# A change to a kernel

A Trainium2 kernel in raw Bass. Each change is traced through the code before it is run; then its result is given, and at the end why.

## The inputs

From the reference program:

~~~python
kernel_name = 'mk_metaformer_d1_conv_nchw512_r2_ff7dfa'
~~~

The reference program's inputs, by name, type and shape:

~~~text
x: float32 [4, 256, 32, 32]
L0_conv_gn_gamma: float32 [256]
L0_conv_gn_beta: float32 [256]
L0_conv_qkv_w: float32 [768, 256, 16]
L0_conv_qkv_b: float32 [768]
L0_conv_proj_w: float32 [256, 256, 5]
L0_conv_proj_b: float32 [256]
~~~

## The kernel

This version passes the check below. Parts that the changes do not touch are left out, as marked.

~~~python
from contextlib import ExitStack
import concourse.bass as bass
from concourse import mybir
F32 = mybir.dt.float32
F16 = mybir.dt.float16
I32 = mybir.dt.int32
ALU = mybir.AluOpType
ACT = mybir.ActivationFunctionType
X = mybir.AxisListType.X
ABSMAX = bass.bass_isa.ReduceOp.absmax
P = 128
NB, T, C = 4, 1024, 256
CT = C // P
HALF = T // 2
TAPS, PTAPS = 16, 5
PH_TAPS = TAPS // 2
SUM_TAPS = 2
SUMS = CT * PH_TAPS // SUM_TAPS
PARTS = SUMS + 4
PAIRS, TILES = 2, 3
STEPS = PAIRS * NB
D = 64
UNITS = 16
SLOTS = 18
SEQW = HALF + PH_TAPS
HW = HALF + 2
LEFT = 4
EXP23 = float(1 << 23)
PROB_BITS = 13
WK, UK, QK, PK = 13, 13, 14, 14
def build(nc, x_tok, w_qkv, b_qkv, gamma, beta, w_proj, b_proj, ident_in, group_in, ramp_in, out_tok):
    with ExitStack() as ctx:
        def sb(name, shape, dt):
            return ctx.enter_context(nc.sbuf_tensor(name, shape, dt))
        def ps(name, shape):
            return ctx.enter_context(nc.psum_tensor(name, shape, F32))
        def sem(name):
            return ctx.enter_context(nc.semaphore(name))
        W = sb("W", [P, TILES, 2, CT, 3, PH_TAPS, P], F16)
        U = sb("U", [P, 2, CT, NB, 3, SEQW], F16)
# ... lines 41 to 47 left out
        eo = arena[:, 0:CT * 2 * SEQW].rearrange("p (c r w) -> p c r w", c=CT, r=2)
        diff = arena[:, CT * 2 * SEQW:2 * CT * 2 * SEQW].rearrange("p (d c w) -> p d c w", d=2, c=CT)
        vT = sb("vT", [P, 8, 2, P], F16)
        hbuf = sb("hbuf", [P, 2, HALF], F32)
        wsum = sb("wsum", [P, 2, SUM_TAPS, P], F32)
        H = [sb(f"H{p}", [P, 2, NB, 2, HW], F16) for p in range(PAIRS)]
        xs = H[0][:, :, :, :, :].rearrange("p a b r w -> p (a b r w)")[:, 0:8192].bitcast(F32) \
            .rearrange("p (n i c) -> p n i c", n=2, i=8)
        wst = H[1][:, :, :, :, :].rearrange("p a b r w -> p (a b r w)")[:, 0:8192].bitcast(F32) \
# ... lines 57 to 59 left out
        ln = sb("ln", [P, NB, 8, 2], F32)
        st = sb("st", [P, 8, 6], F32)
        gs = sb("gs", [P, CT, 4], F32)
        gn = sb("gn", [P, CT, 4], F32)
# ... lines 64 to 67 left out
        am = sb("am", [P, 8], F32)
# ... lines 69 to 71 left out
        wsc = sb("wsc", [P, 2, 6], F32)
# ... lines 73 to 79 left out
        Uf = U[:, :, :, :, :, :].rearrange("p a b c d e -> p (a b c d e)")
        PWN = PAIRS * PTAPS * C
        pws = Wf[:, 0:2 * PWN].bitcast(F32)
        pw = Wf[:, 2 * PWN:4 * PWN].rearrange("p (l a k o) -> p l a k o", l=2, a=PAIRS, k=PTAPS)
        x1, zz, ob = (Wf[:, 4 * PWN + q * 8192:4 * PWN + (q + 1) * 8192].bitcast(F32)
                      .rearrange("p (n i c) -> p n i c", n=2, i=8) for q in range(3))
        xf = Uf[:, 0:8192].bitcast(F32).rearrange("p (n i c) -> p n i c", n=2, i=8)
        base = Uf[:, 8192:16384].bitcast(F32).rearrange("p (n i c) -> p n i c", n=2, i=8)
        pbb = Uf[:, 16384:16896].bitcast(F32)
        hot = Uf[:, 16896:17152].bitcast(F32).rearrange("p (i k) -> p i k", i=8)
        tail = Uf[:, 17152:17152 + 512].bitcast(F32).rearrange("p (f i) -> p f i", i=8)
        taili = Uf[:, 17664:17664 + 256].bitcast(I32).rearrange("p (f i) -> p f i", i=8)
        ramp = sb("ramp_sb", [P, 2, 16], F32)
        alpha = sb("alpha", [P, STEPS], F32)
        nmr = sb("nmr", [P, NB, 8], F32)
        pwsc = sb("pwsc", [P, 2], F32)
# ... lines 96 to 99 left out
        names = """par_in pads x_in0 x_in1 z_done zT_done gstat_done gmm_done ab_done eo_done diff_done uhi_done
            ulo_done ln_sq ln_var gn_var gn_sq ws_in0 ws_in1 wam_done war_done wsc_done wsum_done whi_done wlo_done
            bam_done bar_done conv_done m_done y0_done y1_done yam_done yar_done ysc_done
            s_done nb_done e_done pn_done t_done ph_done pl_done pv_done ht_done hs_done hh_done hl_done
            vt_done vh_done vl_done qk_hi qk_done pw_in pwam_done pwar_done pwsc_done pwhi_done pw_done
            xf_in0 xf_in1 xf_used zf_done nmr_done base_done pj_done pj_used f_var f_sq f_nm o_sum zz_done o_done out_sent0 out_sent1
            c_a c_b c_g c_m c_w c_u c_y c_s c_k c_x c_f c_p c_z""".split()
        S = {n: sem(n) for n in names}
        class Chain:
            def __init__(self, eng, name, run, per_run):
                self.eng, self.sem, self.start, self.per_run, self.n = eng, S[name], run * per_run, per_run, 0
            def done(self, ins):
                ins.then_inc(self.sem, 1)
                self.n += 1
            def wait(self):
                self.eng.wait_ge(self.sem, self.start + self.n)
            def step(self, ins):
                self.done(ins)
                self.wait()
            def end(self):
                assert self.n == self.per_run, (self.sem, self.n, self.per_run)
        def pow2(ch, src, k, scale, inverse):
            v = nc.vector
            ch.step(v.tensor_scalar(inverse, src, 1e-30, None, ALU.max))
            ch.step(v.tensor_scalar(bits[:, 0:1], inverse.bitcast(I32), 0x7F800000, None, ALU.bitwise_and))
            ch.done(v.tensor_scalar(scale.bitcast(I32), bits[:, 0:1], -1.0, (254 + k) * EXP23, ALU.mult, ALU.add))
            ch.step(v.tensor_scalar(inverse.bitcast(I32), bits[:, 0:1], 1.0, -k * EXP23, ALU.mult, ALU.add))
        def rstd(ch, eng, var, eps, out, sq_asked, sq_done, runs):
            v = nc.vector
            n = nt[:, 0, 0:var.shape[-1]]
            s = nt[:, 1, 0:var.shape[-1]]
            q = nt[:, 2, 0:var.shape[-1]]
            v.tensor_scalar(n, var, eps, None, ALU.add).then_inc(S[sq_asked], 1)
            eng.wait_ge(S[sq_done], runs)
            ch.step(v.reciprocal(q, s))
            ch.step(v.tensor_tensor(s, n, q, ALU.mult))
            ch.step(v.tensor_tensor(s, s, q, ALU.mult))
            ch.step(v.tensor_scalar(s, s, -0.5, 1.5, ALU.mult, ALU.add))
            ch.step(v.tensor_tensor(out, q, s, ALU.mult))
        EXTRA = {
            "start": {0: [("ln", 0), ("wmax", 0), ("wscale", 0), ("zT", 0), ("gn", 0), ("gmm", 0), ("wsum", 0),
                          ("split", 0), ("w0", 0), ("w1", 0)]},
            0: {0: [("wmax", 1)], 1: [("wscale", 1)], 2: [("wsum", 1)], 3: [("w0", 1)], 4: [("w1", 1)],
                5: [("ln", 1)], 6: [("zT", 1)], 7: [("wmax", 2), ("gn", 1)], 8: [("wscale", 2), ("gmm", 1), ("split", 1)],
                9: [("wsum", 2)], 10: [("w0", 2), ("w1", 2)], 11: [("ln", 2)], 12: [("zT", 2)],
                13: [("gn", 2), ("ln", 3)], 14: [("gmm", 2), ("split", 2)], 15: [("zT", 3)], 16: [("gn", 3)],
                17: [("gmm", 3), ("split", 3)]},
            3: {1: [("wmax", 3)], 2: [("wscale", 3)], 3: [("wsum", 3)], 5: [("w0", 3)], 7: [("w1", 3)],
                10: [("wmax", 4)], 11: [("wscale", 4)], 12: [("wsum", 4)], 14: [("w0", 4)], 15: [("w1", 4)]},
            4: {3: [("wmax", 5)], 4: [("wscale", 5)], 5: [("wsum", 5)], 6: [("w0", 5)], 7: [("w1", 5)],
                8: [("pads", 0)]},
        }
        LATE = {}
        def late(slot, kind, b, i=0):
            LATE.setdefault(slot, []).append((kind, b, i))
        late(0, "nmr", 0)
        late(1, "pw", 0)
        for b in range(NB):
            for i in range(8):
                q = 8 * b + i
                if i == 0:
                    late(2 + 5 * b, "base", b)
                late(3 + q * 15 // 24 if b < 3 else 18 + i // 2, "tile", b, i)
        for b in range(NB):
            for n, kind in enumerate(("stats", "norm", "sum", "find", "shift", "mark")):
                late(8 + 5 * b + n, kind, b)
        LAST = max(LATE) + 1
        def is_int(v):
            return isinstance(v, int)
        def wait(eng, name, value):
            if not (is_int(value) and value <= 0):
                eng.wait_ge(S[name], value)
        def pa(n, p):
            return p - 1 if is_int(n) and n % NB == 0 else p
        def ba(n, b):
            return (n - 1) % NB if is_int(n) else b - 1
        block = ctx.enter_context(nc.Block())
        @block.sync
        def _(sp):
            xv = x_tok.rearrange("b (j p r) c -> b p j (r c)", j=4, r=2)
            ov = out_tok.rearrange("b (j p r) c -> b p j (r c)", j=4, r=2)
            def load_x(b):
                if b >= 2:
                    sp.wait_ge(S["zT_done"], b - 1)
                sp.dma_start(xs[:, b % 2, :, :].rearrange("p (j r) c -> p j (r c)", r=2), xv[b]) \
                    .then_inc(S[f"x_in{b % 2}"], 16)
            def load_w(m):
                if m >= 1:
                    sp.wait_ge(S["wlo_done"], PARTS * m)
                for c in range(CT):
                    sp.dma_start(wst[:, c].rearrange("p s k o -> p (s k o)"), w_qkv[m, c]).then_inc(S[f"ws_in{c}"], 16)
            load_x(0)
            for dst, src in ((par[:, 0, :], gamma), (par[:, 1, :], beta), (qb[:, :], b_qkv), (ident[:, :], ident_in),
                             (group[:, :], group_in), (ramp[:, :, :].rearrange("p a b -> p (a b)"), ramp_in)):
                sp.dma_start(dst, src).then_inc(S["par_in"], 16)
            load_w(0)
            load_x(1)
# ... lines 197 to 199 left out
            load_x(3)
            for m in range(3, 6):
                load_w(m)
            sp.wait_ge(S["conv_done"], 9 * STEPS)
            sp.dma_start(pws, w_proj).then_inc(S["pw_in"], 16)
            sp.dma_start(pbb, b_proj.to_broadcast([P, C])).then_inc(S["pw_in"], 16)
            for b in range(NB):
                if b >= 2:
                    sp.wait_ge(S["base_done"], b - 1)
                sp.dma_start(xf[:, b % 2, :, :].rearrange("p (j r) c -> p j (r c)", r=2), xv[b]) \
                    .then_inc(S[f"xf_in{b % 2}"], 16)
            for b in range(NB):
                sp.wait_ge(S["o_done"], b + 1)
                sp.dma_start(ov[b], ob[:, b % 2, :, :].rearrange("p (j r) c -> p j (r c)", r=2)) \
                    .then_inc(S[f"out_sent{b % 2}"], 16)
            sp.wait_ge(S["out_sent0"], 32)
            sp.wait_ge(S["out_sent1"], 32)
        @block.gpsimd
        def _(pool):
            g = nc.gpsimd
            def extra(kind, k):
                if kind == "wscale":
                    pool.wait_ge(S["wam_done"], k + 1)
                    g.partition_all_reduce(amr[:, 0:1], am[:, 0:1], P, ABSMAX).then_inc(S["war_done"], 1)
                if kind == "wsum":
                    for h in range(SUMS):
                        c, t = h // (SUMS // CT), h % (SUMS // CT) * SUM_TAPS
                        wait(pool, "wlo_done", PARTS * k + h - 1 if h >= 2 else PARTS * (k - 1) + SUMS)
                        pool.wait_ge(S[f"ws_in{c}"], 16 * (k + 1))
                        g.tensor_tensor(wsum[:, h % 2], wst[:, c, 0, t:t + SUM_TAPS], wst[:, c, 1, t:t + SUM_TAPS],
                                        ALU.add).then_inc(S["wsum_done"], 1)
                if kind == "split":
                    pool.wait_ge(S["eo_done"], 4 * (k + 1))
                    wait(pool, "ulo_done", 3 * k)
                    for d in range(2):
                        g.tensor_tensor(diff[:, d, :, 0:SEQW - 1], eo[:, :, 1, d:d + SEQW - 1], eo[:, :, 0, 1:SEQW],
                                        ALU.subtract).then_inc(S["diff_done"], 1)
                if kind == "pads":
                    pool.wait_ge(S["wlo_done"], 6 * PARTS)
                    for p in range(PAIRS):
                        for e in (0, HW - 1):
                            g.memset(H[p][:, :, :, :, e:e + 1].rearrange("p a b r w -> p (a b r) w"), 0.0) \
                                .then_inc(S["pads"], 1)
            def amax(run):
                pool.wait_ge(S["yam_done"], run + 1)
                g.tensor_tensor(am[:, 6:7], am[:, 2:3], ramp[:, 1, 1:2], ALU.mult)
                pool.drain()
                g.partition_all_reduce(amr[:, 2:3], am[:, 6:7], P, ABSMAX).then_inc(S["yar_done"], 1)
            pool.wait_ge(S["bam_done"], 1)
            g.partition_all_reduce(amr[:, 1:2], am[:, 1:2], P, ABSMAX).then_inc(S["bar_done"], 1)
            g.memset(eo[:, :, :, 0:LEFT], 0.0).then_inc(S["pads"], 1)
            g.memset(eo[:, :, :, LEFT + HALF:SEQW], 0.0).then_inc(S["pads"], 1)
            for kind, k in EXTRA["start"][0]:
                extra(kind, k)
            def step(n, attn, more=None):
                for i in range(SLOTS):
                    for kind, k in EXTRA.get(more, {}).get(i, []):
                        extra(kind, k)
                    if attn and i == 0:
                        amax(3 * n - 1)
                    if i == 6:
                        amax(3 * n)
                    if i == 12:
                        amax(3 * n + 1)
# ... lines 264 to 271 left out
            for i in range(LAST):
                for kind, b, _ in LATE.get(i, []):
                    if kind == "pw":
                        pool.wait_ge(S["pwam_done"], 1)
                        g.partition_all_reduce(amr[:, 3:4], am[:, 3:4], P, ABSMAX).then_inc(S["pwar_done"], 1)
                    if kind == "base":
                        pool.wait_ge(S["pw_in"], 32)
                        pool.wait_ge(S["zf_done"], 8 * (b + 1))
                        g.tensor_tensor(base[:, b % 2], base[:, b % 2], xf[:, b % 2], ALU.add).then_inc(S["c_z"], 1)
                        pool.wait_ge(S["c_z"], b + 1)
                        g.tensor_tensor(base[:, b % 2], base[:, b % 2], pbb[:, :].rearrange("p (o c) -> p o c", o=1)
                                        .to_broadcast([P, 8, C]), ALU.add).then_inc(S["base_done"], 1)
                    if kind == "sum":
                        pool.wait_ge(S["zz_done"], 8 * (b + 1))
                        if b >= 2:
                            pool.wait_ge(S[f"out_sent{b % 2}"], 16)
                        g.tensor_tensor(ob[:, b % 2], x1[:, b % 2], zz[:, b % 2], ALU.add).then_inc(S["o_sum"], 1)
        @block.scalar
        def _(act):
            a = nc.scalar.activation
            def sqrt(asked, done, runs, width):
                act.wait_ge(S[asked], runs)
                a(nt[:, 1, 0:width], nt[:, 0, 0:width], ACT.Sqrt).then_inc(S[done], 1)
            def extra(kind, k):
                j = k % 3
                if kind == "ln":
                    sqrt("ln_var", "ln_sq", k + 1, 8)
                if kind == "gn":
                    sqrt("gn_var", "gn_sq", k + 1, CT)
                    act.wait_ge(S["ab_done"], k + 1)
                    act.wait_ge(S["pads"], 2)
                    wait(act, "ulo_done", 3 * k)
                    wait(act, "diff_done", 2 * k)
                    for c, src in ((0, psS), (1, psT)):
                        for r in range(2):
                            a(eo[:, c, r, LEFT:LEFT + HALF], src[:, r * HALF:(r + 1) * HALF], ACT.Identity,
                              bias=ab[:, c, 1:2], scale=ab[:, c, 0:1]).then_inc(S["eo_done"], 1)
                if kind == "split":
                    act.wait_ge(S["eo_done"], 4 * (k + 1))
                    a(U[:, 0, :, k, 0, 0:SEQW - 1], eo[:, :, 0, 1:SEQW], ACT.Copy).then_inc(S["uhi_done"], 1)
                    for d in range(2):
                        act.wait_ge(S["diff_done"], 2 * k + d + 1)
                        a(U[:, 0, :, k, 1 + d, 0:SEQW - 1], diff[:, d, :, 0:SEQW - 1], ACT.Copy) \
                            .then_inc(S["uhi_done"], 1)
                if kind in ("wsum", "w0", "w1"):
                    act.wait_ge(S["wsc_done"], k + 1)
                    if k >= 3:
                        act.wait_ge(S["conv_done"], 27 + 3 * j + 1 + ("wsum", "w0", "w1").index(kind))
                scale = wsc[:, 0, k:k + 1]
                if kind == "wsum":
                    for h in range(SUMS):
                        act.wait_ge(S["wsum_done"], SUMS * k + h + 1)
                        c, t = h // (SUMS // CT), h % (SUMS // CT) * SUM_TAPS
                        a(W[:, j, 0, c, 0, t:t + SUM_TAPS], wsum[:, h % 2], ACT.Copy, scale=scale) \
                            .then_inc(S["whi_done"], 1)
                if kind in ("w0", "w1"):
                    q = int(kind[1])
                    for c in range(CT):
                        a(W[:, j, 0, c, 1 + q], wst[:, c, q], ACT.Copy, scale=scale).then_inc(S["whi_done"], 1)
            def qk_hi(run, hd):
                act.wait_ge(S["ysc_done"], run + 1)
                a(stack[0:D, hd, 0, :], yqk[0:D, :], ACT.Copy, scale=ysc[0:D, 0:1]).then_inc(S["qk_hi"], 1)
                a(stack[D:P, hd, 1, :], yqk[D:P, :], ACT.Copy, scale=ysc[D:P, 0:1]).then_inc(S["qk_hi"], 1)
            def last_stage(kind, b):
                if kind == "pw":
                    act.wait_ge(S["pwsc_done"], 1)
                    a(pw[:, 0].rearrange("p a k o -> p (a k o)"), pws, ACT.Copy, scale=pwsc[:, 0:1]) \
                        .then_inc(S["pwhi_done"], 1)
                if kind == "base":
                    act.wait_ge(S["nmr_done"], 1)
                    act.wait_ge(S[f"xf_in{b % 2}"], 16 * (b // 2 + 1))
                    if b >= 2:
                        act.wait_ge(S["pj_used"], 8 * (b - 1))
                    for i in range(8):
                        a(base[:, b % 2, i, :], xf[:, b % 2, i, :], ACT.Identity, bias=nmr[:, b, i:i + 1],
                          scale=ln[:, b, i, 1:2]).then_inc(S["zf_done"], 1)
                if kind == "norm":
                    sqrt("f_var", "f_sq", b + 1, 8)
                    act.wait_ge(S["f_nm"], b + 1)
                    wait(act, "o_done", b - 1)
                    for i in range(8):
                        a(zz[:, b % 2, i, :], x1[:, b % 2, i, :], ACT.Identity, bias=nmr[:, b, i:i + 1],
                          scale=ln[:, b, i, 1:2]).then_inc(S["zz_done"], 1)
            def step(n, p, b, attn, conv, more=None):
                k = n - 1
                for i in range(SLOTS if conv else LAST):
                    for kind, e in EXTRA.get(more, {}).get(i, []):
                        extra(kind, e)
                    if attn and i == 0:
                        act.wait_ge(S["vt_done"], k + 1)
                        act.wait_ge(S["ysc_done"], 3 * k + 1)
                        vt = psT[:, :].rearrange("p (s h c) -> p s h c", s=8, h=2)
                        a(vT[:, :, 0, 0:D], vt[:, :, 0, :], ACT.Copy, scale=vscale[:, 0:1]).then_inc(S["vh_done"], 1)
                        a(vT[:, :, 1, D:P], vt[:, :, 1, :], ACT.Copy, scale=vscale[:, 0:1]).then_inc(S["vh_done"], 1)
                    if attn and 1 <= i <= UNITS:
                        u = i - 1
                        act.wait_ge(S["t_done"], 16 * k + u + 1)
                        if u >= 4:
                            act.wait_ge(S["pv_done"], 4 * k + u // 4)
                        a(probT[:, 0, :, u % 4 * P:(u % 4 + 1) * P], psT[:, :].rearrange("p (s t) -> p s t", s=8),
                          ACT.Copy).then_inc(S["ph_done"], 1)
                    if attn and i < UNITS:
                        u, hd = i, i // 8
                        act.wait_ge(S["nb_done"], 16 * k + u + 1)
                        if u:
                            act.wait_ge(S["t_done"], 16 * k + u)
                        a(prob, psS[:, :], ACT.Exp, bias=smx[:, 1:2], scale=esc[:, hd, 0:1],
                          accum_out=smx[:, 2:3]).then_inc(S["e_done"], 1)
                    if conv and i in (2, 8, 14):
                        j = i // 6
                        act.wait_ge(S["conv_done"], 9 * n + 3 * j + 1)
                        wait(act, "y1_done", 3 * n + j)
                        a(m_sb[:, :], bank[0][:, :], ACT.Identity, bias=qb[:, 3 * p + j:3 * p + j + 1],
                          scale=isc[:, 3 * p + j:3 * p + j + 1]).then_inc(S["m_done"], 1)
                    if attn and i == 1:
                        qk_hi(3 * k + 2, 1)
                    if conv and i == 13:
                        qk_hi(3 * n + 1, 0)
                    if attn and i in (5, 9, 13, 17):
                        gi = (i - 5) // 4
                        hd, r = gi // 2, gi % 2
                        R, O = D * hd, D * (1 - hd)
                        act.wait_ge(S["pv_done"], 4 * k + gi + 1)
                        a(hbuf[R:R + D, 0, :], psV[O:O + D, :], ACT.Copy, scale=2.0 ** -PROB_BITS) \
                            .then_inc(S["ht_done"], 1)
                        act.wait_ge(S["hs_done"], 4 * k + gi + 1)
                        a(H[pa(n, p)][R:R + D, 0, ba(n, b), r, 1:1 + HALF], hbuf[R:R + D, 1, :], ACT.Copy) \
                            .then_inc(S["hh_done"], 1)
                    if not conv:
                        for kind, e, _ in LATE.get(i, []):
                            last_stage(kind, e)
# ... lines 403 to 416 left out
            def fresh(b):
                if is_int(b):
                    return b
                pe.reg_mov(batch_reg, b)
                return pe.snap(batch_reg)
# ... lines 422 to 430 left out
            def group_mean(b):
                pe.wait_ge(S["gstat_done"], b + 1)
                mm(psV[:, 0:2 * CT], group[:, :], gs[:, :, 0:2].rearrange("p c k -> p k c"), start=True, stop=True) \
                    .then_inc(S["gmm_done"], 1)
            def project(b, i):
                q, (j, r) = 8 * b + i, (i // 2, i % 2)
                if i == 0:
                    pe.wait_ge(S["hl_done"], 4 * (NB + b + 1))
                if q == 0:
                    pe.wait_ge(S["pw_done"], 1)
                    pe.wait_ge(S["pads"], 6)
                if q < 3:
                    pe.wait_ge(S[("m_done", "y0_done", "y1_done")[q]], 3 * STEPS)
                else:
                    pe.wait_ge(S["pj_used"], q - 2)
                for p in range(PAIRS):
                    for t in range(PTAPS):
                        d = r + t - 2
                        col = 1 + d // 2 + j * P
                        for hl, wl in ((0, 0), (0, 1), (1, 0)):
                            last = mm(bank[q % 3][:, p * C:(p + 1) * C], H[p][:, hl, b, d % 2, col:col + P],
                                      pw[:, wl, p, t, :], start=(t == 0 and hl + wl == 0),
                                      stop=(t == PTAPS - 1 and hl == 1), skip_group_check=True)
                last.then_inc(S["pj_done"], 1)
# ... lines 455 to 538 left out
        def _(dve):
            v = nc.vector
            def layer_norm_stats(ch, src, dst):
                for i in range(8):
                    ch.done(v.bn_stats(st[:, i, :], src[:, i, :]))
                ch.wait()
                for i in range(8):
                    ch.done(v.bn_aggr(dst[:, i, :], st[:, i, :]))
                ch.wait()
            def layer_norm(b):
                ch = Chain(dve, "c_a", b, 21)
                dve.wait_ge(S[f"x_in{b % 2}"], 16 * (b // 2 + 1))
                layer_norm_stats(ch, xs[:, b % 2], ln[:, b])
                rstd(ch, dve, ln[:, b, :, 1], 1e-6, ln[:, b, :, 1], "ln_var", "ln_sq", b + 1)
                ch.end()
                for i in range(8):
                    v.tensor_scalar(xs[:, b % 2, i, :], xs[:, b % 2, i, :], ln[:, b, i, 0:1], ln[:, b, i, 1:2],
                                    ALU.subtract, ALU.mult).then_inc(S["z_done"], 1)
            def group_norm(b):
                ch = Chain(dve, "c_g", b, 19)
                dve.wait_ge(S["zT_done"], b + 1)
                for c, src in ((0, psS), (1, psT)):
                    for r in range(2):
                        ch.done(v.bn_stats(st[:, 2 * c + r, :], src[:, r * HALF:(r + 1) * HALF]))
                ch.wait()
                for c in range(CT):
                    ch.done(v.bn_aggr(gs[:, c, 0:2], st[:, 2 * c:2 * c + 2, :].rearrange("p a b -> p (a b)")))
                ch.wait()
                ch.step(v.tensor_tensor(gs[:, :, 2], gs[:, :, 0], gs[:, :, 0], ALU.mult))
                v.tensor_tensor(gs[:, :, 1], gs[:, :, 1], gs[:, :, 2], ALU.add).then_inc(S["gstat_done"], 1)
                dve.wait_ge(S["gmm_done"], b + 1)
                ch.step(v.tensor_copy(gn[:, :, 0:2].rearrange("p c k -> p k c"),
                                      psV[:, 0:2 * CT].rearrange("p (k c) -> p k c", k=2)))
                ch.step(v.tensor_tensor(gn[:, :, 2], gn[:, :, 0], gn[:, :, 0], ALU.mult))
                ch.step(v.tensor_tensor(gn[:, :, 3], gn[:, :, 1], gn[:, :, 2], ALU.subtract))
                rstd(ch, dve, gn[:, :, 3], 1e-5, gn[:, :, 1], "gn_var", "gn_sq", b + 1)
                ch.step(v.tensor_tensor(gn[:, :, 1], gn[:, :, 1], par[:, 0, :], ALU.mult))
                ch.step(v.tensor_tensor(gn[:, :, 2], gn[:, :, 0], gn[:, :, 1], ALU.mult))
                ch.step(v.tensor_tensor(gn[:, :, 2], par[:, 1, :], gn[:, :, 2], ALU.subtract))
                wait(dve, "eo_done", 4 * b)
                ch.done(v.tensor_scalar(ab[:, :, 0], gn[:, :, 1], usc[:, 0:1], None, ALU.mult))
                v.tensor_scalar(ab[:, :, 1], gn[:, :, 2], usc[:, 0:1], None, ALU.mult).then_inc(S["ab_done"], 1)
                ch.end()
            def split(b):
                for q in range(3):
                    dve.wait_ge(S["uhi_done"], 3 * b + q + 1)
                    if q:
                        dve.wait_ge(S["diff_done"], 2 * b + q)
                    src = eo[:, :, 0, 1:SEQW] if q == 0 else diff[:, q - 1, :, 0:SEQW - 1]
                    v.tensor_tensor(U[:, 1, :, b, q, 0:SEQW - 1], src, U[:, 0, :, b, q, 0:SEQW - 1], ALU.subtract) \
                        .then_inc(S["ulo_done"], 1)
            def weights(kind, m):
                j = m % 3
                if kind == "wmax":
                    for c in range(CT):
                        dve.wait_ge(S[f"ws_in{c}"], 16 * (m + 1))
                        v.tensor_reduce(am[:, 4 + c:5 + c], wst[:, c].rearrange("p s k o -> p (s k o)"), X, ALU.max,
                                        apply_absolute_value=True).then_inc(S["c_m"], 1)
                if kind == "wscale":
                    ch = Chain(dve, "c_w", m, 4)
                    dve.wait_ge(S["c_m"], 2 * (m + 1))
                    v.tensor_tensor(am[:, 0:1], am[:, 4:5], am[:, 5:6], ALU.max).then_inc(S["wam_done"], 1)
                    dve.wait_ge(S["war_done"], m + 1)
                    pow2(ch, amr[:, 0:1], WK, wsc[:, 0, m:m + 1], wsc[:, 1, m:m + 1])
                    v.tensor_tensor(isc[:, m:m + 1], wsc[:, 1, m:m + 1], usc[:, 1:2], ALU.mult) \
                        .then_inc(S["wsc_done"], 1)
                    ch.end()
                if kind == "wsum":
                    for h in range(SUMS):
                        c, t = h // (SUMS // CT), h % (SUMS // CT) * SUM_TAPS
                        dve.wait_ge(S["whi_done"], PARTS * m + h + 1)
                        v.scalar_tensor_tensor(W[:, j, 1, c, 0, t:t + SUM_TAPS], wsum[:, h % 2],
                                               wsc[:, 0, m:m + 1], W[:, j, 0, c, 0, t:t + SUM_TAPS],
                                               ALU.mult, ALU.subtract).then_inc(S["wlo_done"], 1)
                if kind in ("w0", "w1"):
                    q = int(kind[1])
                    for c in range(CT):
                        dve.wait_ge(S["whi_done"], PARTS * m + SUMS + 2 * q + c + 1)
                        v.scalar_tensor_tensor(W[:, j, 1, c, 1 + q], wst[:, c, q], wsc[:, 0, m:m + 1],
                                               W[:, j, 0, c, 1 + q], ALU.mult, ALU.subtract) \
                            .then_inc(S["wlo_done"], 1)
            def extra(kind, k):
                if kind == "ln":
                    layer_norm(k)
                if kind == "gn":
                    group_norm(k)
                if kind == "split":
                    split(k)
                weights(kind, k)
            def scale_y(run, j, n):
                ch = Chain(dve, ("c_u", "c_y")[j > 0], n if j == 0 else 2 * n + j - 1, 4 if j == 0 else 5)
                dve.wait_ge(S["yar_done"], run + 1)
                if j == 0:
                    pow2(ch, amr[:, 2:3], QK, vscale[:, 0:1], ysc[:, 1:2])
                    v.tensor_copy(vsc[:, bass.ds(n, 1)], ysc[:, 1:2]).then_inc(S["ysc_done"], 1)
                else:
                    pow2(ch, amr[:, 2:3], QK, ysc[:, 0:1], ysc[:, 1:2])
                    ch.step(v.tensor_scalar(esc[:, j - 1, 0:1], ysc[:, 1:2], ysc[:, 1:2], D ** -0.5, ALU.mult, ALU.mult))
                    v.tensor_scalar(esc[:, j - 1, 1:2], esc[:, j - 1, 0:1], -1.0, None, ALU.mult) \
                        .then_inc(S["ysc_done"], 1)
                ch.end()
            def finish_y(n, p, j):
                y = yv if j == 0 else yqk
                dve.wait_ge(S["conv_done"], 9 * n + 3 * j + 3)
                dve.wait_ge(S["m_done"], 3 * n + j + 1)
                v.scalar_tensor_tensor(y[:, HALF:T], bank[2][:, :], isc[:, 3 * p + j:3 * p + j + 1], m_sb[:, :], ALU.mult,
                                       ALU.add).then_inc(S["y1_done"], 1)
                dve.wait_ge(S["y1_done"], 3 * n + j + 1)
                dve.wait_ge(S["y0_done"], 3 * n + j + 1)
                v.tensor_reduce(am[:, 2:3], y[:, :], X, ALU.max, apply_absolute_value=True).then_inc(S["yam_done"], 1)
            def qk_lo(run, hd, runs):
                ch = Chain(dve, "c_k", runs, 3)
# ... lines 651 to 655 left out
                ch.step(v.tensor_copy(stack[0:D, hd, 1, :], stack[D:P, hd, 1, :]))
                v.tensor_copy(stack[0:D, hd, 2, :], stack[D:P, hd, 2, :]).then_inc(S["qk_done"], 1)
                ch.end()
            def project(b, i):
                q = 8 * b + i
                ch = Chain(dve, "c_x", q, 1)
                if i == 0:
                    dve.wait_ge(S["base_done"], b + 1)
                    wait(dve, "o_sum", b - 1)
                dve.wait_ge(S["pj_done"], q + 1)
                x = x1[:, b % 2, i, :]
                ch.step(v.scalar_tensor_tensor(x, bank[q % 3][:, 0:C], alpha[:, b:b + 1], base[:, b % 2, i, :],
                                               ALU.mult, ALU.add))
                v.scalar_tensor_tensor(x, bank[q % 3][:, C:2 * C], alpha[:, NB + b:NB + b + 1], x, ALU.mult, ALU.add) \
                    .then_inc(S["pj_used"], 1)
                ch.end()
            LF = 52
            chains = [Chain(dve, "c_f", b, LF) for b in range(NB)]
            def last_stage(kind, b):
                ch, stats, z = chains[b], ln[:, b], zz[:, b % 2]
                if kind == "nmr":
                    v.scalar_tensor_tensor(nmr[:, :, :], ln[:, :, :, 0], -1.0, ln[:, :, :, 1], ALU.mult, ALU.mult) \
                        .then_inc(S["nmr_done"], 1)
                if kind == "pw":
                    cp = Chain(dve, "c_p", 0, 4)
                    dve.wait_ge(S["pw_in"], 32)
                    v.tensor_reduce(am[:, 3:4], pws, X, ALU.max, apply_absolute_value=True).then_inc(S["pwam_done"], 1)
                    dve.wait_ge(S["pwar_done"], 1)
                    pow2(cp, amr[:, 3:4], PK, pwsc[:, 0:1], pwsc[:, 1:2])
                    v.tensor_scalar(alpha[:, :], vsc[:, :], pwsc[:, 1:2], None, ALU.mult).then_inc(S["pwsc_done"], 1)
# ... lines 686 to 688 left out
                                           pw[:, 0].rearrange("p a k o -> p (a k o)"), ALU.mult, ALU.subtract) \
                        .then_inc(S["pw_done"], 1)
                if kind == "stats":
                    dve.wait_ge(S["pj_used"], 8 * (b + 1))
                    layer_norm_stats(ch, x1[:, b % 2], stats)
                if kind == "norm":
                    rstd(ch, dve, stats[:, :, 1], 1e-5, stats[:, :, 1], "f_var", "f_sq", b + 1)
                    v.scalar_tensor_tensor(nmr[:, b, :], stats[:, :, 0], -1.0, stats[:, :, 1], ALU.mult, ALU.mult) \
                        .then_inc(S["f_nm"], 1)
                score = tail[:, 0:3, :]
                mark, shl, shr, a1, a2 = (tail[:, 6 + q, :] for q in range(5))
                if kind == "find":
                    dve.wait_ge(S["zz_done"], 8 * (b + 1))
                    for w, off in enumerate((32, 40, 48)):
                        ch.step(v.scalar_tensor_tensor(hot, z[:, :, off:off + 16], 0.5,
# ... lines 704 to 743 left out
            def step(n, p, b, attn, conv, more=None):
                k = n - 1
                for i in range(SLOTS if conv else LAST):
# ... lines 747 to 798 left out
                    if attn and i in (5, 9, 13, 17):
                        gi = (i - 5) // 4
                        hd, r = gi // 2, gi % 2
                        R = D * hd
# ... lines 803 to 834 left out
def kernel(x, L0_conv_gn_gamma, L0_conv_gn_beta, L0_conv_qkv_w, L0_conv_qkv_b, L0_conv_proj_w, L0_conv_proj_b):
# ... lines 836 to 848 left out
    ramp = np.tile(np.concatenate([16 - np.arange(16), np.arange(16)]).astype(np.float32), (P, 1))
# ... lines 850 to 861 left out
    for name, a in data.items():
        arrays[name] = np.ascontiguousarray(a)
        args.append(nc.dram_tensor(name, a.shape, mybir.dt.from_np(a.dtype), kind="ExternalInput").ap())
    args.append(nc.dram_tensor("out_tok", (NB, T, C), F32, kind="ExternalOutput").ap())
# ... lines 866 to 870 left out
~~~

## The check

Each version is built for the chip and then run in the instruction-level simulator with its race detector on. The run must end, and the outputs must be finite and agree with the reference within bounds. A version can fail by a data race, a semaphore race, a deadlock, NaN or inf, wrong values, a read of memory that it has not written, or a refusal by the build. The simulator fills memory that was never written with NaN and refuses most reads of bytes that still belong to an earlier tile.

## Change 1, to the kernel above

~~~diff
--- before.py
+++ after.py
@@ -89,6 +89,7 @@
         hot = Uf[:, 16896:17152].bitcast(F32).rearrange("p (i k) -> p i k", i=8)
         tail = Uf[:, 17152:17152 + 512].bitcast(F32).rearrange("p (f i) -> p f i", i=8)
         taili = Uf[:, 17664:17664 + 256].bitcast(I32).rearrange("p (f i) -> p f i", i=8)
+        xst = Uf[:, 17920:17920 + 192].bitcast(F32).rearrange("p (n i k) -> p n i k", n=2, i=8)
         ramp = sb("ramp_sb", [P, 2, 16], F32)
         alpha = sb("alpha", [P, STEPS], F32)
         nmr = sb("nmr", [P, NB, 8], F32)
@@ -100,9 +101,9 @@
         names = """par_in pads x_in0 x_in1 z_done zT_done gstat_done gmm_done ab_done eo_done diff_done uhi_done
             ulo_done ln_sq ln_var gn_var gn_sq ws_in0 ws_in1 wam_done war_done wsc_done wsum_done whi_done wlo_done
             bam_done bar_done conv_done m_done y0_done y1_done yam_done yar_done ysc_done
-            s_done nb_done e_done pn_done t_done ph_done pl_done pv_done ht_done hs_done hh_done hl_done
+            s_done nb_done e_done pn_done t_done ph_done pl_done pv_done ht_done hs_done hh_done hl_done z_nm bn_done pws_in
             vt_done vh_done vl_done qk_hi qk_done pw_in pwam_done pwar_done pwsc_done pwhi_done pw_done
-            xf_in0 xf_in1 xf_used zf_done nmr_done base_done pj_done pj_used f_var f_sq f_nm o_sum zz_done o_done out_sent0 out_sent1
+            xf_in0 xf_in1 xf_used zf_done base_done pj_done pj_used f_var f_sq f_nm o_sum zz_done o_done out_sent0 out_sent1
             c_a c_b c_g c_m c_w c_u c_y c_s c_k c_x c_f c_p c_z""".split()
         S = {n: sem(n) for n in names}
         class Chain:
@@ -136,33 +137,39 @@
             ch.step(v.tensor_tensor(s, s, q, ALU.mult))
             ch.step(v.tensor_scalar(s, s, -0.5, 1.5, ALU.mult, ALU.add))
             ch.step(v.tensor_tensor(out, q, s, ALU.mult))
+        def tile_weights(m, slots):
+            stages = ("wmax0", "wmax1", "wscale", "wsum0", "wsum1", "w00", "w01", "w10", "w11")
+            return [(slot, (kind, m)) for slot, kind in zip(slots, stages)]
+        def table(*lists):
+            t = {}
+            for slot, entry in sorted(sum(lists, []), key=lambda e: e[0]):
+                t.setdefault(slot, []).append(entry)
+            return t
+        def batch_input(b, ln, zT, gn, gmm, split):
+            return [(ln, ("ln", b)), (zT, ("zT", b)), (gn, ("gn", b)), (gmm, ("gmm", b)), (split, ("split", b))]
         EXTRA = {
-            "start": {0: [("ln", 0), ("wmax", 0), ("wscale", 0), ("zT", 0), ("gn", 0), ("gmm", 0), ("wsum", 0),
-                          ("split", 0), ("w0", 0), ("w1", 0)]},
-            0: {0: [("wmax", 1)], 1: [("wscale", 1)], 2: [("wsum", 1)], 3: [("w0", 1)], 4: [("w1", 1)],
-                5: [("ln", 1)], 6: [("zT", 1)], 7: [("wmax", 2), ("gn", 1)], 8: [("wscale", 2), ("gmm", 1), ("split", 1)],
-                9: [("wsum", 2)], 10: [("w0", 2), ("w1", 2)], 11: [("ln", 2)], 12: [("zT", 2)],
-                13: [("gn", 2), ("ln", 3)], 14: [("gmm", 2), ("split", 2)], 15: [("zT", 3)], 16: [("gn", 3)],
-                17: [("gmm", 3), ("split", 3)]},
-            3: {1: [("wmax", 3)], 2: [("wscale", 3)], 3: [("wsum", 3)], 5: [("w0", 3)], 7: [("w1", 3)],
-                10: [("wmax", 4)], 11: [("wscale", 4)], 12: [("wsum", 4)], 14: [("w0", 4)], 15: [("w1", 4)]},
-            4: {3: [("wmax", 5)], 4: [("wscale", 5)], 5: [("wsum", 5)], 6: [("w0", 5)], 7: [("w1", 5)],
-                8: [("pads", 0)]},
+            "start": {0: [("ln", 0), ("wmax0", 0), ("wmax1", 0), ("wscale", 0), ("gn", 0), ("wsum0", 0), ("wsum1", 0),
+                          ("split", 0), ("w00", 0), ("w01", 0), ("w10", 0), ("w11", 0)]},
+            0: table(batch_input(1, 0, 2, 2, 3, 3), tile_weights(1, (1, 1, 2, 3, 3, 4, 4, 5, 5)),
+                     batch_input(2, 6, 8, 8, 9, 9), tile_weights(2, (7, 7, 8, 9, 9, 10, 10, 11, 11)),
+                     batch_input(3, 12, 14, 14, 15, 15)),
+            3: table(tile_weights(3, (1, 2, 3, 3, 4, 5, 6, 7, 8)), tile_weights(4, (10, 11, 12, 12, 13, 14, 15, 16, 17))),
+            4: table(tile_weights(5, (2, 3, 4, 4, 5, 6, 7, 8, 9)), [(10, ("pads", 0))]),
         }
         LATE = {}
         def late(slot, kind, b, i=0):
             LATE.setdefault(slot, []).append((kind, b, i))
-        late(0, "nmr", 0)
+        late(0, "pwmax", 0)
         late(1, "pw", 0)
         for b in range(NB):
             for i in range(8):
                 q = 8 * b + i
                 if i == 0:
-                    late(2 + 5 * b, "base", b)
-                late(3 + q * 15 // 24 if b < 3 else 18 + i // 2, "tile", b, i)
+                    late((0, 2, 8, 14)[b], "base", b)
+                late(2 + q * 16 // 24 if b < 3 else 18 + i // 2, "tile", b, i)
         for b in range(NB):
             for n, kind in enumerate(("stats", "norm", "sum", "find", "shift", "mark")):
-                late(8 + 5 * b + n, kind, b)
+                late((7, 13, 19, 24)[b] + n, kind, b)
         LAST = max(LATE) + 1
         def is_int(v):
             return isinstance(v, int)
@@ -200,8 +207,9 @@
             load_x(3)
             for m in range(3, 6):
                 load_w(m)
+            sp.wait_ge(S["conv_done"], 9 * STEPS - 6)
+            sp.dma_start(pws, w_proj).then_inc(S["pws_in"], 16)
             sp.wait_ge(S["conv_done"], 9 * STEPS)
-            sp.dma_start(pws, w_proj).then_inc(S["pw_in"], 16)
             sp.dma_start(pbb, b_proj.to_broadcast([P, C])).then_inc(S["pw_in"], 16)
             for b in range(NB):
                 if b >= 2:
@@ -221,8 +229,8 @@
                 if kind == "wscale":
                     pool.wait_ge(S["wam_done"], k + 1)
                     g.partition_all_reduce(amr[:, 0:1], am[:, 0:1], P, ABSMAX).then_inc(S["war_done"], 1)
-                if kind == "wsum":
-                    for h in range(SUMS):
+                if kind in ("wsum0", "wsum1"):
+                    for h in range(int(kind[4]) * SUMS // 2, (int(kind[4]) + 1) * SUMS // 2):
                         c, t = h // (SUMS // CT), h % (SUMS // CT) * SUM_TAPS
                         wait(pool, "wlo_done", PARTS * k + h - 1 if h >= 2 else PARTS * (k - 1) + SUMS)
                         pool.wait_ge(S[f"ws_in{c}"], 16 * (k + 1))
@@ -230,10 +238,22 @@
                                         ALU.add).then_inc(S["wsum_done"], 1)
                 if kind == "split":
                     pool.wait_ge(S["eo_done"], 4 * (k + 1))
-                    wait(pool, "ulo_done", 3 * k)
-                    for d in range(2):
-                        g.tensor_tensor(diff[:, d, :, 0:SEQW - 1], eo[:, :, 1, d:d + SEQW - 1], eo[:, :, 0, 1:SEQW],
-                                        ALU.subtract).then_inc(S["diff_done"], 1)
+                    seq = (eo[:, :, 0, 1:SEQW], diff[:, 0, :, 0:SEQW - 1], diff[:, 1, :, 0:SEQW - 1])
+                    def difference(d):
+                        wait(pool, "ulo_done", 3 * k)
+                        g.tensor_tensor(seq[1 + d], eo[:, :, 1, d:d + SEQW - 1], seq[0], ALU.subtract) \
+                            .then_inc(S["diff_done"], 1)
+                    def low(q):
+                        if q:
+                            pool.wait_ge(S["diff_done"], 2 * k + q)
+                        pool.wait_ge(S["uhi_done"], 3 * k + q + 1)
+                        g.tensor_tensor(U[:, 1, :, k, q, 0:SEQW - 1], seq[q], U[:, 0, :, k, q, 0:SEQW - 1],
+                                        ALU.subtract).then_inc(S["ulo_done"], 1)
+                    difference(0)
+                    low(0)
+                    difference(1)
+                    low(1)
+                    low(2)
                 if kind == "pads":
                     pool.wait_ge(S["wlo_done"], 6 * PARTS)
                     for p in range(PAIRS):
@@ -275,7 +295,7 @@
                         pool.wait_ge(S["pwam_done"], 1)
                         g.partition_all_reduce(amr[:, 3:4], am[:, 3:4], P, ABSMAX).then_inc(S["pwar_done"], 1)
                     if kind == "base":
-                        pool.wait_ge(S["pw_in"], 32)
+                        pool.wait_ge(S["pw_in"], 16)
                         pool.wait_ge(S["zf_done"], 8 * (b + 1))
                         g.tensor_tensor(base[:, b % 2], base[:, b % 2], xf[:, b % 2], ALU.add).then_inc(S["c_z"], 1)
                         pool.wait_ge(S["c_z"], b + 1)
@@ -296,6 +316,10 @@
                 j = k % 3
                 if kind == "ln":
                     sqrt("ln_var", "ln_sq", k + 1, 8)
+                    act.wait_ge(S["z_nm"], k + 1)
+                    for i in range(8):
+                        a(xs[:, k % 2, i, :], xs[:, k % 2, i, :], ACT.Identity, bias=nmr[:, k, i:i + 1],
+                          scale=ln[:, k, i, 1:2]).then_inc(S["z_done"], 1)
                 if kind == "gn":
                     sqrt("gn_var", "gn_sq", k + 1, CT)
                     act.wait_ge(S["ab_done"], k + 1)
@@ -313,21 +337,20 @@
                         act.wait_ge(S["diff_done"], 2 * k + d + 1)
                         a(U[:, 0, :, k, 1 + d, 0:SEQW - 1], diff[:, d, :, 0:SEQW - 1], ACT.Copy) \
                             .then_inc(S["uhi_done"], 1)
-                if kind in ("wsum", "w0", "w1"):
+                if kind in ("wsum0", "wsum1", "w00", "w01", "w10", "w11"):
                     act.wait_ge(S["wsc_done"], k + 1)
                     if k >= 3:
-                        act.wait_ge(S["conv_done"], 27 + 3 * j + 1 + ("wsum", "w0", "w1").index(kind))
+                        act.wait_ge(S["conv_done"], 27 + 3 * j + 1 + ("ws", "w0", "w1").index(kind[:2]))
                 scale = wsc[:, 0, k:k + 1]
-                if kind == "wsum":
-                    for h in range(SUMS):
+                if kind in ("wsum0", "wsum1"):
+                    for h in range(int(kind[4]) * SUMS // 2, (int(kind[4]) + 1) * SUMS // 2):
                         act.wait_ge(S["wsum_done"], SUMS * k + h + 1)
                         c, t = h // (SUMS // CT), h % (SUMS // CT) * SUM_TAPS
                         a(W[:, j, 0, c, 0, t:t + SUM_TAPS], wsum[:, h % 2], ACT.Copy, scale=scale) \
                             .then_inc(S["whi_done"], 1)
-                if kind in ("w0", "w1"):
-                    q = int(kind[1])
-                    for c in range(CT):
-                        a(W[:, j, 0, c, 1 + q], wst[:, c, q], ACT.Copy, scale=scale).then_inc(S["whi_done"], 1)
+                if kind in ("w00", "w01", "w10", "w11"):
+                    q, c = int(kind[1]), int(kind[2])
+                    a(W[:, j, 0, c, 1 + q], wst[:, c, q], ACT.Copy, scale=scale).then_inc(S["whi_done"], 1)
             def qk_hi(run, hd):
                 act.wait_ge(S["ysc_done"], run + 1)
                 a(stack[0:D, hd, 0, :], yqk[0:D, :], ACT.Copy, scale=ysc[0:D, 0:1]).then_inc(S["qk_hi"], 1)
@@ -338,7 +361,6 @@
                     a(pw[:, 0].rearrange("p a k o -> p (a k o)"), pws, ACT.Copy, scale=pwsc[:, 0:1]) \
                         .then_inc(S["pwhi_done"], 1)
                 if kind == "base":
-                    act.wait_ge(S["nmr_done"], 1)
                     act.wait_ge(S[f"xf_in{b % 2}"], 16 * (b // 2 + 1))
                     if b >= 2:
                         act.wait_ge(S["pj_used"], 8 * (b - 1))
@@ -551,9 +573,8 @@
                 layer_norm_stats(ch, xs[:, b % 2], ln[:, b])
                 rstd(ch, dve, ln[:, b, :, 1], 1e-6, ln[:, b, :, 1], "ln_var", "ln_sq", b + 1)
                 ch.end()
-                for i in range(8):
-                    v.tensor_scalar(xs[:, b % 2, i, :], xs[:, b % 2, i, :], ln[:, b, i, 0:1], ln[:, b, i, 1:2],
-                                    ALU.subtract, ALU.mult).then_inc(S["z_done"], 1)
+                v.scalar_tensor_tensor(nmr[:, b, :], ln[:, b, :, 0], -1.0, ln[:, b, :, 1], ALU.mult, ALU.mult) \
+                    .then_inc(S["z_nm"], 1)
             def group_norm(b):
                 ch = Chain(dve, "c_g", b, 19)
                 dve.wait_ge(S["zT_done"], b + 1)
@@ -579,21 +600,13 @@
                 ch.done(v.tensor_scalar(ab[:, :, 0], gn[:, :, 1], usc[:, 0:1], None, ALU.mult))
                 v.tensor_scalar(ab[:, :, 1], gn[:, :, 2], usc[:, 0:1], None, ALU.mult).then_inc(S["ab_done"], 1)
                 ch.end()
-            def split(b):
-                for q in range(3):
-                    dve.wait_ge(S["uhi_done"], 3 * b + q + 1)
-                    if q:
-                        dve.wait_ge(S["diff_done"], 2 * b + q)
-                    src = eo[:, :, 0, 1:SEQW] if q == 0 else diff[:, q - 1, :, 0:SEQW - 1]
-                    v.tensor_tensor(U[:, 1, :, b, q, 0:SEQW - 1], src, U[:, 0, :, b, q, 0:SEQW - 1], ALU.subtract) \
-                        .then_inc(S["ulo_done"], 1)
             def weights(kind, m):
                 j = m % 3
-                if kind == "wmax":
-                    for c in range(CT):
-                        dve.wait_ge(S[f"ws_in{c}"], 16 * (m + 1))
-                        v.tensor_reduce(am[:, 4 + c:5 + c], wst[:, c].rearrange("p s k o -> p (s k o)"), X, ALU.max,
-                                        apply_absolute_value=True).then_inc(S["c_m"], 1)
+                if kind in ("wmax0", "wmax1"):
+                    c = int(kind[4])
+                    dve.wait_ge(S[f"ws_in{c}"], 16 * (m + 1))
+                    v.tensor_reduce(am[:, 4 + c:5 + c], wst[:, c].rearrange("p s k o -> p (s k o)"), X, ALU.max,
+                                    apply_absolute_value=True).then_inc(S["c_m"], 1)
                 if kind == "wscale":
                     ch = Chain(dve, "c_w", m, 4)
                     dve.wait_ge(S["c_m"], 2 * (m + 1))
@@ -603,27 +616,23 @@
                     v.tensor_tensor(isc[:, m:m + 1], wsc[:, 1, m:m + 1], usc[:, 1:2], ALU.mult) \
                         .then_inc(S["wsc_done"], 1)
                     ch.end()
-                if kind == "wsum":
-                    for h in range(SUMS):
+                if kind in ("wsum0", "wsum1"):
+                    for h in range(int(kind[4]) * SUMS // 2, (int(kind[4]) + 1) * SUMS // 2):
                         c, t = h // (SUMS // CT), h % (SUMS // CT) * SUM_TAPS
                         dve.wait_ge(S["whi_done"], PARTS * m + h + 1)
                         v.scalar_tensor_tensor(W[:, j, 1, c, 0, t:t + SUM_TAPS], wsum[:, h % 2],
                                                wsc[:, 0, m:m + 1], W[:, j, 0, c, 0, t:t + SUM_TAPS],
                                                ALU.mult, ALU.subtract).then_inc(S["wlo_done"], 1)
-                if kind in ("w0", "w1"):
-                    q = int(kind[1])
-                    for c in range(CT):
-                        dve.wait_ge(S["whi_done"], PARTS * m + SUMS + 2 * q + c + 1)
-                        v.scalar_tensor_tensor(W[:, j, 1, c, 1 + q], wst[:, c, q], wsc[:, 0, m:m + 1],
-                                               W[:, j, 0, c, 1 + q], ALU.mult, ALU.subtract) \
-                            .then_inc(S["wlo_done"], 1)
+                if kind in ("w00", "w01", "w10", "w11"):
+                    q, c = int(kind[1]), int(kind[2])
+                    dve.wait_ge(S["whi_done"], PARTS * m + SUMS + 2 * q + c + 1)
+                    v.scalar_tensor_tensor(W[:, j, 1, c, 1 + q], wst[:, c, q], wsc[:, 0, m:m + 1],
+                                           W[:, j, 0, c, 1 + q], ALU.mult, ALU.subtract).then_inc(S["wlo_done"], 1)
             def extra(kind, k):
                 if kind == "ln":
                     layer_norm(k)
                 if kind == "gn":
                     group_norm(k)
-                if kind == "split":
-                    split(k)
                 weights(kind, k)
             def scale_y(run, j, n):
                 ch = Chain(dve, ("c_u", "c_y")[j > 0], n if j == 0 else 2 * n + j - 1, 4 if j == 0 else 5)
@@ -656,6 +665,9 @@
                 ch.step(v.tensor_copy(stack[0:D, hd, 1, :], stack[D:P, hd, 1, :]))
                 v.tensor_copy(stack[0:D, hd, 2, :], stack[D:P, hd, 2, :]).then_inc(S["qk_done"], 1)
                 ch.end()
+            def tile_stats(b, i):
+                dve.wait_ge(S["pj_used"], 8 * b + i + 1)
+                v.bn_stats(xst[:, b % 2, i, :], x1[:, b % 2, i, :]).then_inc(S["bn_done"], 1)
             def project(b, i):
                 q = 8 * b + i
                 ch = Chain(dve, "c_x", q, 1)
@@ -669,17 +681,17 @@
                 v.scalar_tensor_tensor(x, bank[q % 3][:, C:2 * C], alpha[:, NB + b:NB + b + 1], x, ALU.mult, ALU.add) \
                     .then_inc(S["pj_used"], 1)
                 ch.end()
-            LF = 52
+                if q:
+                    tile_stats((q - 1) // 8, (q - 1) % 8)
+            LF = 44
             chains = [Chain(dve, "c_f", b, LF) for b in range(NB)]
             def last_stage(kind, b):
                 ch, stats, z = chains[b], ln[:, b], zz[:, b % 2]
-                if kind == "nmr":
-                    v.scalar_tensor_tensor(nmr[:, :, :], ln[:, :, :, 0], -1.0, ln[:, :, :, 1], ALU.mult, ALU.mult) \
-                        .then_inc(S["nmr_done"], 1)
+                if kind == "pwmax":
+                    dve.wait_ge(S["pws_in"], 16)
+                    v.tensor_reduce(am[:, 3:4], pws, X, ALU.max, apply_absolute_value=True).then_inc(S["pwam_done"], 1)
                 if kind == "pw":
                     cp = Chain(dve, "c_p", 0, 4)
-                    dve.wait_ge(S["pw_in"], 32)
-                    v.tensor_reduce(am[:, 3:4], pws, X, ALU.max, apply_absolute_value=True).then_inc(S["pwam_done"], 1)
                     dve.wait_ge(S["pwar_done"], 1)
                     pow2(cp, amr[:, 3:4], PK, pwsc[:, 0:1], pwsc[:, 1:2])
                     v.tensor_scalar(alpha[:, :], vsc[:, :], pwsc[:, 1:2], None, ALU.mult).then_inc(S["pwsc_done"], 1)
@@ -689,8 +701,12 @@
                                            pw[:, 0].rearrange("p a k o -> p (a k o)"), ALU.mult, ALU.subtract) \
                         .then_inc(S["pw_done"], 1)
                 if kind == "stats":
-                    dve.wait_ge(S["pj_used"], 8 * (b + 1))
-                    layer_norm_stats(ch, x1[:, b % 2], stats)
+                    if b == NB - 1:
+                        tile_stats(b, 7)
+                    dve.wait_ge(S["bn_done"], 8 * (b + 1))
+                    for i in range(8):
+                        ch.done(v.bn_aggr(stats[:, i, :], xst[:, b % 2, i, :]))
+                    ch.wait()
                 if kind == "norm":
                     rstd(ch, dve, stats[:, :, 1], 1e-5, stats[:, :, 1], "f_var", "f_sq", b + 1)
                     v.scalar_tensor_tensor(nmr[:, b, :], stats[:, :, 0], -1.0, stats[:, :, 1], ALU.mult, ALU.mult) \
~~~

### Trace

1. Hunks in order.
 - `xst`: new view of `Uf[:, 17920:18112]`. Semaphores `z_nm`, `bn_done`, `pws_in` added and `nmr_done` removed.
 - `EXTRA` rebuilt with finer weight stages. `start` no longer lists `("zT",0)` and `("gmm",0)`. `LATE` slots move.
 - Sync: `pws` loads at `conv_done` 66 on `pws_in`; `pw_in` carries only `pbb`.
 - Pool: `wsum` halved; `split` also makes `U[:, 1]`; `base` waits `pw_in` 16.
 - ACT: normalises `xs` with `nmr`; weight stages split; `nmr_done` wait dropped.
 - DVE: `nmr` per batch in `layer_norm`; `split` removed; `tile_stats` into `xst`; `pwmax` separate; `LF` 44.

2. Space and aliasing of `xst`. U has 2·2·4·3·520 = 24960 fp16 elements. `taili` ends at 17920, and `xst` takes 192 elements = 96 fp32 = 2·8·6. It overlays U's low half. Can conv still read it? The first write follows `project`'s `pj_done` wait. PE issues projections after conv, and the Trainium skill (TensorE: Matmul & The Clock Gate) states matmuls complete in program order. Closed.

3. Early `pws`. STEPS = 8, so the wait is 66 = 63 + 3. Conv releases are three per tile j, as the ACT waits `9 * n + 3 * j + 1` show, so 66 means j=0 of step 7 is finished. W per j is 2·2·3·8·128 = 12288 elements; `pws` is 0:5120 and `pw` 5120:10240, both in j=0. No later conv reads them. `pwmax` waits `pws_in` 16, one DMA, full count. Pool's `pw_in` 16 is the single `pbb` DMA. No mixed increments remain.

4. LayerNorm. DVE: 16 stats/aggr steps + 5 in `rstd` = 21, the chain's constant. The nmr instruction reads `ln` after `ch.step` waited, and increments `z_nm`. ACT waits `z_nm` k+1, then writes `xs` in place, 8 `z_done` per batch as before. DVE's `bn_stats` reads of `xs` had been waited for. `base(b)` on ACT reads `nmr[:, b]` and `ln[:, b]`; both are rewritten only by stats/norm(b), after `project(b,0)` waited `base_done` b+1, which follows `zf_done`. The dropped `nmr_done` wait is covered by `z_nm`.

5. Split on Pool, k=0: difference(0) → `diff_done` 1; low(0) waits `uhi_done` 1; difference(1) → 2; low(1) waits diff 1, uhi 2; low(2) waits 2, 3. ACT needs only `eo_done` 4, then diff 1 and 2. No cycle. k=3: difference waits `ulo_done` 9, which implies uhi 9, so ACT has left `diff`. ACT's gn(3) rewrite of `eo` waits ulo 9 and diff 6, covering both Pool reads. The partitions stay the same between Pool instructions, and waits exist anyway. SBUF fp16 subtraction is legal on Pool.

6. Who overwrites `arena` after the last split? DVE used to make the low-part reads; now Pool reads `diff[1]` in step 0 slot 15. Lines 41 to 47 may overlay attention buffers on `arena`, and those lines are left out. Pool's later `amax(2)` in step 1 gives one edge to DVE through `yar_done`, but whether it precedes the first overlaying write depends on unprinted parts of `step`. This stays an open risk.

7. Weights. SUMS = 8, PARTS = 12. wsum0 has h 0..3, wsum1 4..7; w00, w01, w10, w11 wait whi 9, 10, 11, 12 within a tile, matching ACT's order. `wsum[:, h % 2]` reuse: h=4 waits wlo 3, so h=2 is consumed. h=0 of k=1 waits wlo 8. The sort is stable by slot, so all engines see one order. In step 0, tile 1 ends at slot 5 and tile 2 at slot 11, before conv j=1 (slot 6) and j=2 (slot 12), if conv takes six slots a tile as ACT's slots 2, 8, 14 suggest.

8. Reloads. Tile 3: wsum at slot 3 waits conv 28, w00 at 5 waits 29, w10 at 7 waits 30. `("ws","w0","w1").index(kind[:2])` gives 0, 1, 2. Tile 4 waits 31, 32, 33 at slots 12, 14, 16. Tile 5 finishes at step 4 slot 9 and `pads` at 10 waits wlo 72. Conv is ahead of each in slot order.

9. Missing `zT` 0 and `gmm` 0. DVE's `group_norm(0)` waits `zT_done` 1 and `gmm_done` 1. If PE's prologue walks `EXTRA["start"]`, nothing supplies them and the kernel hangs; if it calls `z_transpose(0)` and `group_mean(0)` directly, nothing changes. The prologue is left out. Old list entries alone do not decide it, since the list also serves the other three engines.

10. gn/gmm slot pairs 2/3, 8/9, 14/15. DVE and ACT block in gn until PE's gmm in the next slot. ACT's `m_sb` at slot 2 comes after gn(1); PE needs `m_done` 1 only when bank 0 is reused for the next tile, near slot 6. Slots 8 and 14 repeat this. No visible cycle.

11. Last stage. Tile slots: q=0 at 2, q=8 at 7, q=16 at 12, q=24 at 18, q=31 at 21. `tile_stats(0,7)` runs in project q=8 at slot 7, appended before stats(0). stats(1) at 13 needs q=16 (12); stats(2) at 19 needs q=24 (18); stats(3) at 24 adds `tile_stats(3,7)`. Batch 2 reuses `xst[:, 0]` from q=17, slot 13, long after stats(0)'s `bn_aggr` wait. Closed by `ch.wait()`. Dropping 8 `bn_stats` gives 52 − 8 = 44.

12. Other late waits. project(2,0) at 12 needs `o_sum` 1 (slot 9) and `base_done` 3. base(2) at 8 needs `pj_used` 8, reached at slot 6. base(3) at 14 needs 16, reached at slot 12. project(3,0) at 18 needs `o_sum` 2, slot 15. norm(2) at 20 needs `o_done` 1, slot 12; norm(3) at 25 needs 2, slot 18. `mark(b)` precedes `find(b+1)`, so `hot` and `tail` never overlap batches. base(0) at slot 0 writes U only after `xf_in0`, itself after conv 72.

13. Weighing. No printed line shows a fault. Two points hang on unseen lines: the PE prologue (a hang, met first) and the `arena` overlay (a race). The riskiest printed new accesses are Pool's reads of `eo` and `diff`, closed by `wait(act, "ulo_done", 3 * k)` and the `ulo_done` wait inside `difference`. The forecast is a pass, with deadlock as the main alternative.

Verdict before the run: it passes the check (chance of passing: 70 in 100).

### Result

The version passed the check.

## Why change 1 passed

A near version failed with a data race:

~~~text
RaceCondition: Single-core race (core 0)
READ(U) without proper synchronization with prior op WRITE(U) which is DVE instruction #1393, but this READ is only synchronized with DVE instructions through #1392.
Prior Instruction I-13965 : DVE BNStats wait:S[pj_used]>=16 out=[dt.float32@U_set+9050:[[12480, 128], [1, 6]]] in=[dt.float32@W_set+8960:[[18432, 128], [1, 256]]]  update:S[bn_done]++1
Current Instruction I-13974 : DVE BNStatsAggregate out=[dt.float32@ln_set+30:[[64, 128], [1, 2]]] in=[dt.float32@U_set+9050:[[12480, 128], [1, 6]]]  update:S[c_f]++1
~~~

From that version to this one:

~~~diff
--- before.py
+++ after.py
@@ -682,6 +682,6 @@
                     .then_inc(S["pj_used"], 1)
                 ch.end()
-                if i:
-                    tile_stats(b, i - 1)
+                if q:
+                    tile_stats((q - 1) // 8, (q - 1) % 8)
             LF = 44
             chains = [Chain(dve, "c_f", b, LF) for b in range(NB)]
@@ -702,5 +702,6 @@
                         .then_inc(S["pw_done"], 1)
                 if kind == "stats":
-                    tile_stats(b, 7)
+                    if b == NB - 1:
+                        tile_stats(b, 7)
                     dve.wait_ge(S["bn_done"], 8 * (b + 1))
                     for i in range(8):
~~~

The easiest place to break is the count that `stats` trusts: `dve.wait_ge(S["bn_done"], 8 * (b + 1))`. It proves batch b's eight results only if no later batch's `tile_stats` runs before any of them. `LATE` puts q=17 at slot 2 + 17 * 16 // 24 = 13, appended ahead of `stats` of batch 1, also at slot 13.

The near version called `tile_stats(b, i - 1)` under `if i:` and left tile 7 to `stats`. At slot 13, 15 increments had been issued; q=17 issued tile (2,0) as the 16th, and (1,7) became the 17th. The wait for 16 could then be met without (1,7). The message fits: the write at U_set+9050 is 8960 + 48 + 42, which is `xst[:, 1, 7]`, its wait is `pj_used` 16, and the reader writes ln_set+30, which is `ln[:, 1, 7]`.

Here `if q:` with `tile_stats((q - 1) // 8, (q - 1) % 8)` issues (1,7) inside q=16, slot 12, as the 16th. Only the last batch leaves tile 7 to `stats`, and no later tile exists to overtake it. The rule comes from the message: the reader was synchronized only through the preceding DVE instruction. The Trainium skill (TensorE: Matmul & The Clock Gate) gives VectorE a strict FIFO queue, so the `bn_done` increments follow issue order.

On a chip. No chip run of this version is shown, and a pass in the simulator leaves that open.

The trace in hindsight. The forecast was right. Step 11 decided it: it placed q=16 at slot 12 before `stats` of batch 1 at 13, and q=17 at slot 13. It did not count `bn_done` against 8 * (b + 1), the point where the near version failed, and step 13 named Pool's reads of `eo` and `diff` as the riskiest instead. Steps 6 and 9 rested on left-out lines (the `arena` overlays and the PE prologue); the pass settles both for the simulator only. Step 3's claim about later conv reads, step 8's conv order and step 10's PE timing also leaned on unprinted lines, and the passing run bears them out as far as the checker sees. Step 5's word fp16 is unsupported for `eo` and `diff`: the dtype of `arena` is not printed, and a low part made by subtracting the fp16 copy in `U[:, 0]` presupposes a wider source. The pass shows only that the subtraction is accepted.

To carry over. When per-tile work that increments a counter is deferred and interleaved across batches, list the increments in issue order and check that the one completing each `8 * (b + 1)` belongs to that batch's last tile.
